# A change to a kernel

A Trainium2 kernel in raw Bass. Each change is traced through the code before it is run; then its result is given, and at the end why.

## The inputs

The reference program's inputs, by name, type and shape:

~~~text
x: float32 [2, 192, 64, 64]
L0_conv_w_qkv: float32 [576, 192]
L0_conv_b_qkv: float32 [576]
L0_conv_w_dw: float32 [576, 1, 3, 3]
L0_conv_b_dw: float32 [576]
L0_conv_w_proj: float32 [192, 192]
L0_conv_b_proj: float32 [192]
L0_conv_temperature: float32 [4, 1, 1]
L1_conv_ln_w: float32 [192]
L1_conv_ln_b: float32 [192]
L1_conv_Wq: float32 [192, 192]
L1_conv_Wk: float32 [192, 192]
L1_conv_Wv: float32 [192, 192]
L1_conv_w1: float32 [1]
L1_conv_w2: float32 [1]
~~~

## The kernel

This version passes the check below. Parts that the changes do not touch are left out, as marked.

~~~python
from contextlib import ExitStack
import concourse.bass as bass
from concourse import mybir
F32 = mybir.dt.float32
F16 = mybir.dt.float16
F32R = mybir.dt.float32r
ALU = mybir.AluOpType
ACT = mybir.ActivationFunctionType
AX_X = mybir.AxisListType.X
B, C, HH, WW = 2, 192, 64, 64
N = HH * WW
HEADS, HD = 4, 48
CT, CP = 2, 96
P = 128
HALF = 64
KR = HALF + HD
CH = 512
NCH = N // CH
KT = N // P
NB = 1024
NBL = N // NB
# ... lines 22 to 28 stand in the diff
MOVES = 16 * (4 + 4 + 2 + 4)
TILES_PAIR = 3
# ... lines 31 to 39 stand in the diff
    with ExitStack() as ctx:
        def sb(name, shape, dt=F32):
            return ctx.enter_context(nc.sbuf_tensor(name, shape, dt))
        def sem(name):
            return ctx.enter_context(nc.semaphore(name))
        NT = B * CT
        xin = sb("gn_x", [CP, NT, N])
        group = sb("gn_group", [CP, CP])
        stats = sb("gn_stats", [CP, NT, NCH, 6])
        mv = sb("gn_mv", [CP, NT, 2])
        mean = sb("gn_mean", [CP, NT])
        dev = sb("gn_dev", [CP, NT])
        var = sb("gn_var", [CP, NT])
        half = sb("gn_half", [CP, NT])
        y = sb("gn_y", [CP, NT])
# ... lines 55 to 65 left out
        with nc.Block() as block:
# ... lines 67 to 77 left out
            def _(pool):
# ... lines 79 to 81 left out
                pool.tensor_tensor(y[:, :], var[:, :], half[:, :], ALU.pow).then_inc(powed, 1)
# ... lines 83 to 89 left out
            def _(dve):
# ... lines 91 to 106 left out
                link(dve.tensor_tensor(dev[:, :], dev[:, :], dev[:, :], ALU.mult))
# ... lines 108 to 113 left out
                link(dve.scalar_tensor_tensor(out=t[:, :], in0=var[:, :], scalar=-0.5, in1=y[:, :], op0=ALU.mult, op1=ALU.mult))
                link(dve.tensor_tensor(t[:, :], t[:, :], y[:, :], ALU.mult))
                link(dve.scalar_tensor_tensor(out=y[:, :], in0=t[:, :], scalar=1.5, in1=y[:, :], op0=ALU.add, op1=ALU.mult))
                for i in range(NT):
                    dve.tensor_scalar(xin[:, i, :], xin[:, i, :], mean[:, i:i + 1], y[:, i:i + 1],
                                      ALU.subtract, ALU.mult).then_inc(z_made, 1)
class Uses:
    def __init__(self, base):
        self.base, self.n = base, 0
    def next(self):
        self.n += 1
        return self.base + self.n - 1, (self.n - 1) % 2
def layer0(nc, z_dram, w_qkv, vecs, temperature, consts, ss_dram, rn_dram, o_dram):
    with ExitStack() as ctx:
        def sb(name, shape, dt=F32):
            return ctx.enter_context(nc.sbuf_tensor(name, shape, dt))
        def psum(name, shape):
            return ctx.enter_context(nc.psum_tensor(name, shape, F32))
        def sem(name):
            return ctx.enter_context(nc.semaphore(name))
        ZS = 4
        z = sb("z", [CP, ZS, CT, CH])
        w = sb("w", [CP, TILES_PAIR, CT, P])
        vec = sb("vec", [P, TILES_PAIR, TAPS + 2])
        pad = sb("pad", [KR, PW, PW])
# ... lines 139 to 144 stand in the diff
        mhalf = sb("mhalf", [P, 2, KT])
        u = sb("u", [KR, NB])
        hi = sb("hi", [KR, 2, NB], F16)
        lo = sb("lo", [KR, 2, NB], F16)
        q_a = sb("q_a", [P, 2, N], F16)
        k_a = sb("k_a", [P, 2, N], F16)
        q_b = sb("q_b", [P, 2, N // 2], F16)
        k_b = sb("k_b", [P, 2, N], F16)
        vt = sb("vt", [P, 2, KT, HALF])
        prob = sb("prob", [P, PR, NB])
        acc_s = sb("acc_s", [P, CH])
        rden = sb("rden", [P, CH])
        o_s = sb("o_s", [P, 2, CH])
        ident = sb("ident", [P, P])
        ones_blk = sb("ones_blk", [P, P])
# ... lines 160 to 166 stand in the diff
        z_in = [sem(f"z_in{i}") for i in range(ZS)]
        w_in = [sem(f"w_in{i}") for i in range(TILES_PAIR)]
        const_in = sem("const_in")
        help_full = sem("help_full")
        help_free = sem("help_free")
        conv_op = sem("conv_op")
        sq_done = sem("sq_done")
        ss_out = sem("ss_out")
        ss_in = sem("ss_in")
        norm_asked = sem("norm_asked")
        powed = sem("powed")
        norm_op = sem("norm_op")
        rn_out = sem("rn_out")
        rn_in = sem("rn_in")
        unit_op = sem("unit_op")
        lo_done = sem("lo_done")
        split_in = [sem(f"split_in{i}") for i in range(2)]
        cur_set = sem("cur_set")
        scores = sem("scores")
        exped = sem("exped")
        pv_done = sem("pv_done")
        acc_free = sem("acc_free")
        o_op = sem("o_op")
        o_out = sem("o_out")
        o_stored = sem("o_stored")
# ... lines 192 to 197 stand in the diff
            @block.sync
            def _(sp):
                sp.dma_start(ident[:, :], consts["ident"]).then_inc(const_in, 16)
                sp.dma_start(ones_blk[:, :], consts["ones_blk"]).then_inc(const_in, 16)
                sp.dma_start(den_sel[:, :], consts["den_sel"]).then_inc(const_in, 16)
                sp.dma_start(temp[:, :], temperature.partition_broadcast(P)).then_inc(const_in, 16)
                def load_w(slot, tile):
                    sp.dma_start(w[:, slot, :, :].rearrange("p c (h o) -> p c h o", h=2)[:, :, :, 0:HD],
                                 w_qkv[tile]).then_inc(w_in[slot], 16)
                    for h in range(2):
                        sp.dma_start(vec[h * HALF:h * HALF + HD, slot, :], vecs[tile, h]).then_inc(w_in[slot], 16)
                def load_z(chunks, tile, batch, taken):
                    for c in chunks:
                        if taken is not None:
                            sp.wait_ge(help_full, taken + c % ZS)
                        sp.dma_start(z[:, c % ZS, :, :],
                                     z_dram[batch, :, c * CH:(c + 1) * CH].rearrange("(t p) n -> p t n", p=CP)
                                     ).then_inc(z_in[c % ZS], 16)
                def store_block(g, j):
                    sp.wait_ge(o_op, NBL * g + j + 2)
                    for h in range(2):
                        sp.dma_start(o_dram[g, :, j * NB + h * CH:j * NB + (h + 1) * CH],
                                     o_s[h * HALF:h * HALF + HD, j % 2, :]).then_inc(o_out, 16)
                    sp.wait_ge(o_out, 32 * (NBL * g + j + 1))
# ... lines 222 to 233 stand in the diff
                        sp.dma_start(sq[h * HALF:h * HALF + HD, :],
                                     rn_dram[h:h + 1, :].partition_broadcast(HD)).then_inc(rn_in, 16)
                def split_out(slot, k, scores_needed):
                    if scores_needed is not None:
                        sp.wait_ge(scores, scores_needed)
                    for c in range(4):
                        cols = slice(c * NB, (c + 1) * NB)
                        half = slice(c * CH, (c + 1) * CH)
                        sp.wait_ge(unit_op, 8 * k + 2 * c + 2)
                        for dst, src in ((q_a[0:HD], hi[0:HD]), (q_a[HD:2 * HD], hi[0:HD]), (k_a[0:HD], hi[HALF:KR]),
                                         (k_a[2 * HD:P], hi[HALF:HALF + REST])):
                            sp.dma_start(dst[:, slot, cols], src[:, c % 2, :]).then_inc(split_in[c % 2], 16)
                        for r in range(4):
                            sp.dma_start(k_b[r * REST:r * REST + TAIL, slot, cols], hi[HALF + REST:KR, c % 2, :]).then_inc(split_in[c % 2], 16)
                        sp.wait_ge(lo_done, 4 * k + c + 1)
                        for dst, src in ((k_a[HD:2 * HD], lo[HALF:KR]), (q_a[2 * HD:P], lo[0:REST])):
                            sp.dma_start(dst[:, slot, cols], src[:, c % 2, :]).then_inc(split_in[c % 2], 16)
                        for r in range(4):
                            sp.dma_start(q_b[r * REST:r * REST + TAIL, slot, half], lo[REST:HD, c % 2, (r % 2) * CH:(r % 2 + 1) * CH]
                                         ).then_inc(split_in[c % 2], 16)
                sp.sem_inc(o_stored, 2)
                sp.wait_ge(zero_set, 1)
                for t in range(TILES_PAIR):
                    load_w(t, t)
# ... lines 258 to 265 stand in the diff
                    base, g = USE_FIRST + i * USE_PAIR, 2 * i
                    if not last:
                        sp.wait_ge(conv_op, CONV_OPS * (3 * i + 2))
                        for t in range(2):
                            load_w(t, 3 * i + 3 + t)
# ... lines 271 to 277 stand in the diff
                    store_block(g, 2)
                    store_block(g, 3)
                    base, g = base + USE_EVEN, g + 1
                    if not last:
                        sp.wait_ge(conv_op, CONV_OPS * (3 * i + 3))
                        load_w(2, 3 * i + 5)
                        nxt = (i + 1) // 2
                        load_z(range(4), 3 * i + 3, nxt, base)
                        load_z(range(4, 8), 3 * i + 3, nxt, base + 1)
# ... lines 287 to 294 stand in the diff
                        split_out(0, g + 1, 2 * STEPS * g + 1)
                    store_block(g, 2)
                    store_block(g, 3)
                with sp.Fori(0, PAIRS - 1) as i:
                    pair(i, False)
                pair(PAIRS - 1, True)
            @block.gpsimd
            def _(pool):
# ... lines 303 to 308 stand in the diff
                pool.memset(vt[:, :, :, HD:HD + 1], 1.0).then_inc(vt_set, 1)
                def prepare(k, convs):
                    pool.wait_ge(conv_op, CONV_OPS * convs)
                    for c in range(4):
                        cols = slice(c * NB, (c + 1) * NB)
                        pool.tensor_tensor(sq[:, cols], qk[:, cols], qk[:, cols], ALU.mult).then_inc(sq_done, 1)
                    pool.wait_ge(norm_asked, k + 1)
                    pool.tensor_tensor(nry[:, :, :], nrm[:, :, :], mhalf[:, :, :], ALU.pow).then_inc(powed, 1)
                    for c in range(4):
# ... lines 318 to 323 stand in the diff
                    if not last:
                        prepare(2 * i + 2, 3 * i + 4)
                with pool.Fori(0, PAIRS - 1) as i:
                    pair(i, False)
                pair(PAIRS - 1, True)
            @block.scalar
            def _(act):
                def head(slot, g):
                    act.wait_ge(cur_set, g + 1)
                    for a in range(STEPS):
                        act.wait_ge(scores, 2 * (STEPS * g + a) + 2)
# ... lines 335 to 341 stand in the diff
                    head(1, 2 * i + 1)
                    head(0, 2 * i + 2)
                head(1, 2 * PAIRS - 1)
            @block.tensor
            def _(pe):
                def project(slot, tile, c, use):
                    n, bank = use
                    helper_free(n)
                    pe.wait_ge(z_in[c % ZS], 16 * (2 * tile + c // ZS + 1))
                    for t in range(CT):
                        ins = pe.matmul(ps_h[0:KR, bank, :], w[:, slot, t, 0:KR], z[:, c % ZS, t, :],
                                        start=(t == 0), stop=(t == CT - 1))
                    ins.then_inc(help_full, 1)
# ... lines 355 to 366 stand in the diff
                    for m4 in range(4):
                        m = q * 4 + m4
                        ins = pe.transpose(ps_h[:, bank, m4 * P:m4 * P + KR], vv[:, m * P:(m + 1) * P], ident[0:KR, 0:KR])
                    ins.then_inc(help_full, 1)
                def denominators(g, j, use):
                    n, bank = use
                    helper_free(n)
                    pe.wait_ge(acc_free, NBL * g + j + 3)
                    pe.matmul(ps_h[:, bank, :], den_sel[:, :], acc_s[:, :], start=True, stop=True).then_inc(help_full, 1)
                uses = Uses(0)
                pe.wait_ge(const_in, 16 * NCONST)
# ... lines 378 to 385 stand in the diff
                pe.wait_ge(conv_op, CONV_OPS * 2)
                for q in range(8):
                    transpose_v(q, uses.next())
                def score(slot, g, a):
                    if a == 0:
                        for c in range(2):
                            pe.wait_ge(split_in[c], MOVES * 2 * (g + 1))
                    for n in (a, a + 1):
                        j, m = n // KT, n % KT
                        pe.wait_ge(exped, STEPS * g + n + 1)
                        for h in range(2):
                            cols = slice(j * NB + h * CH, j * NB + (h + 1) * CH)
                            pe.matmul(ps_s[:, n % 2, h * CH:(h + 1) * CH], k_a[:, slot, m * P:(m + 1) * P],
                                      q_a[:, slot, cols], start=True, stop=False)
                    for n in (a, a + 1):
                        j, m = n // KT, n % KT
                        for h in range(2):
                            r = REST * (2 * (n % 2) + h)
                            pe.matmul(ps_s[:, n % 2, h * CH:(h + 1) * CH], k_b[r:r + TAIL, slot, m * P:(m + 1) * P],
                                      q_b[r:r + TAIL, slot, j * CH:(j + 1) * CH], start=False, stop=True).then_inc(scores, 1)
                def head(slot, g, base, prep, last=False):
                    uses = Uses(base)
                    def weigh(a):
                        j, m = a // KT, a % KT
                        pe.wait_ge(exped, STEPS * g + a + 3)
                        if m == 0:
                            pe.wait_ge(acc_free, NBL * g + j + 1)
                        for h in range(2):
                            ins = pe.matmul(ps_a[h * HALF:(h + 1) * HALF, j % 2, :], vt[:, slot, m, :],
                                            prob[:, a % PR, h * CH:(h + 1) * CH], start=(m == 0), stop=(m == KT - 1))
                        ins.then_inc(pv_done, 1)
                    for a in range(0, STEPS, 2):
                        if a + 2 < STEPS:
                            score(slot, g, a + 2)
                        elif not last:
                            score(1 - slot, g + 1, 0)
                        if a == 0:
                            pe.wait_ge(help_free, base - 1)
                        weigh(a)
                        weigh(a + 1)
                        for n in (a, a + 1):
                            j, m = n // KT, n % KT
                            prep(j, m, uses)
                            if j >= 1 and m == DEN_AT[j]:
                                denominators(g, j - 1, uses.next())
                    denominators(g, NBL - 1, uses.next())
                def even(i):
                    def prep(j, m, uses):
                        if j == 0 and m in range(3, 19, 2):
# ... lines 435 to 442 stand in the diff
                def odd(i, last):
                    def prep(j, m, uses):
                        if last:
                            return
                        if j == 0 and m in range(3, 19, 2):
# ... lines 448 to 455 stand in the diff
                            project(1, 3 * i + 4, m - 22, uses.next())
                        if j == 3 and m in range(16, 32, 2):
                            if m == 16:
                                pe.wait_ge(conv_op, CONV_OPS * (3 * i + 5))
                            transpose_v((m - 16) // 2, uses.next())
                    head(1, 2 * i + 1, USE_FIRST + i * USE_PAIR + USE_EVEN, prep, last)
                pe.wait_ge(help_free, USE_FIRST)
                score(0, 0, 0)
                with pe.Fori(0, PAIRS - 1) as i:
                    even(i)
                    odd(i, False)
                even(PAIRS - 1)
                odd(PAIRS - 1, True)
            @block.vector
            def _(dve):
                def full(n):
                    dve.wait_ge(help_full, n + 1)
                def evac_project(slot, c, use):
                    n, bank = use
                    full(n)
                    rows = slice(1 + c * ROWS, 1 + (c + 1) * ROWS)
                    dve.tensor_scalar(pad[:, rows, 1:WW + 1], ps_h[0:KR, bank, :].rearrange("p (r c) -> p r c", c=WW),
                                      vec[0:KR, slot, 0:1], None, ALU.add).then_inc(help_free, 1)
                def conv(slot, dst, tiles, n_free):
                    dve.wait_ge(help_free, n_free)
                    for tap in range(TAPS):
                        dy, dx = tap // 3, tap % 3
                        for h in range(2):
                            r0 = h * (HH // 2)
                            src = pad[:, r0 + dy:r0 + dy + HH // 2, dx:dx + WW]
                            out = dst[:, h * N // 2:(h + 1) * N // 2].rearrange("p (r c) -> p r c", c=WW)
                            if tap == 0:
                                ins = dve.tensor_scalar(out, src, vec[0:KR, slot, 1:2], vec[0:KR, slot, 10:11],
                                                        ALU.mult, ALU.add)
                            else:
                                dve.wait_ge(conv_op, CONV_OPS * tiles + 2 * tap + h - 1)
# ... lines 492 to 501 stand in the diff
                        dve.wait_ge(rn_out, 16 * k)
# ... lines 503 to 517 stand in the diff
                        cols = slice(c * NB, (c + 1) * NB)
                        if c >= 1:
                            dve.wait_ge(lo_done, 4 * k + c)
                        elif not (isinstance(k, int) and k == 0):
                            dve.wait_ge(lo_done, 4 * k)
                        for h in range(2):
                            r = slice(h * HALF, h * HALF + HD)
                            ins = dve.tensor_tensor(u[r, :], qk[r, cols], sq[r, cols], ALU.mult)
                        ins.then_inc(unit_op, 1)
                        dve.wait_ge(unit_op, 8 * k + 2 * c + 1)
                        if c >= 2 or not (isinstance(k, int) and k == 0):
                            dve.wait_ge(split_in[c % 2], MOVES * (2 * k + c // 2))
                        dve.tensor_copy(hi[:, c % 2, :], u[:, :]).then_inc(unit_op, 1)
                def evac_vt(slot, q, use):
                    n, bank = use
                    full(n)
                    dve.tensor_copy(vt[:, slot, q * 4:(q + 1) * 4, 0:HD],
                                    ps_h[:, bank, :].rearrange("p (m d) -> p m d", d=P)[:, :, slot * HALF:slot * HALF + HD]
                                    ).then_inc(help_free, 1)
                def set_cur(slot, g):
# ... lines 538 to 545 stand in the diff
                    dve.tensor_copy(acc_s[:, :], ps_a[:, j % 2, :]).then_inc(acc_free, 1)
                def finish(g, j, use):
                    n, bank = use
                    full(n)
                    dve.reciprocal(rden[:, :], ps_h[:, bank, :]).then_inc(help_free, 1)
                    dve.wait_ge(help_free, n + 1)
                    dve.wait_ge(o_stored, NBL * g + j + 1)
                    dve.tensor_tensor(o_s[:, j % 2, :], acc_s[:, :], rden[:, :], ALU.mult).then_inc(o_op, 1)
                dve.sem_inc(acc_free, 2)
                dve.sem_inc(o_op, 1)
                dve.wait_ge(const_in, 16 * NCONST)
                dve.tensor_scalar(tabs[:, :], temp[:, :], -1.0, None, ALU.mult).then_inc(vstep, 1)
# ... lines 558 to 578 stand in the diff
                norms(0)
                conv(1, vv, 1, 24)
                split(0)
                dve.wait_ge(vt_set, 2)
                for q in range(8):
                    evac_vt(0, q, uses.next())
                def even(i):
                    uses = Uses(USE_FIRST + i * USE_PAIR)
                    g = 2 * i
                    set_cur(1, g + 1)
                    dve.wait_ge(w_in[2], 48 * (i + 1))
                    for c in range(8):
                        evac_project(2, c, uses.next())
# ... lines 592 to 599 stand in the diff
                    split(g + 1)
                    copy_acc(g, 2)
                    finish(g, 2, uses.next())
                    dve.wait_ge(pv_done, STEPS * g + 1)
                    for q in range(8):
                        evac_vt(1, q, uses.next())
                    copy_acc(g, 3)
                    finish(g, 3, uses.next())
                def odd(i, last):
                    uses = Uses(USE_FIRST + i * USE_PAIR + USE_EVEN)
                    g = 2 * i + 1
                    if not last:
                        set_cur(0, g + 1)
                        dve.wait_ge(w_in[0], 48 * (i + 2))
                        for c in range(8):
                            evac_project(0, c, uses.next())
                        conv(0, qk, 3 * i + 3, uses.base + uses.n)
# ... lines 617 to 624 stand in the diff
                        v_uses = uses.base + uses.n
                    copy_acc(g, 1)
                    finish(g, 1, uses.next())
                    if not last:
                        norms(g + 1)
                        conv(1, vv, 3 * i + 4, v_uses)
                        split(g + 1)
                    copy_acc(g, 2)
                    finish(g, 2, uses.next())
                    if not last:
                        dve.wait_ge(pv_done, STEPS * g + 1)
                        for q in range(8):
                            evac_vt(0, q, uses.next())
                    copy_acc(g, 3)
                    finish(g, 3, uses.next())
# ... lines 640 to 644 left out
def layer1(nc, x, o_dram, weights, consts, m_dram, r_dram, res_dram, q_dram, out):
    with ExitStack() as ctx:
        def sb(name, shape, dt=F32, scope=None):
            return (scope or ctx).enter_context(nc.sbuf_tensor(name, shape, dt))
        def psum(name, shape):
            return ctx.enter_context(nc.psum_tensor(name, shape, F32))
        def sem(name):
            return ctx.enter_context(nc.semaphore(name))
        QB = 1024
        NQ = N // QB
# ... lines 655 to 662 left out
        gp = sb("gp", [P, CT, N])
        g = gp[0:CP, :, :]
        prob = [gp[:, s, :] for s in range(2)]
        vb = sb("vb", [P, N])
        rn = sb("rn", [P, N])
# ... lines 668 to 689 left out
        sums = sb("sums", [P, 2, NQ])
# ... lines 691 to 693 left out
        with ExitStack() as first:
            xg = sb("xg", [CP, CT, N], F32, first)
# ... lines 696 to 698 left out
        kst = sb("kst", [P, RT, N], F32R)
# ... lines 700 to 742 left out
        exped = sem("exped1")
# ... lines 744 to 760 left out
        with nc.Block() as block:
            @block.sync
            def _(sp):
# ... lines 764 to 771 left out
                def image(b):
# ... lines 773 to 820 left out
                    def load_q(row, s):
                        sp.wait_ge(s_full, b * USE + PRO + NQ * (row - 1))
                        sp.dma_start(qs[:, s, :, :].bitcast(F32), q_dram[:, bass.ds(row * P, P)].rearrange("(t p) n -> p t n", p=P)
                                     ).then_inc(qs_in[s], 16)
                    def load_res(row, s):
                        sp.wait_ge(ot_stored, RB * b + row + 1)
                        sp.dma_start(res[:, s, :, :], res_dram[b, :, bass.ds(row * P, P)].rearrange("(t p) n -> p t n", p=CP)
                                     ).then_inc(res_in[s], 16)
                    def store(row, s):
                        sp.wait_ge(t_free, TR + turn(b, row + 1, -1) + 1)
                        sp.dma_start(out[b, :, bass.ds(row * P, P)].rearrange("(t p) n -> p t n", p=CP),
# ... lines 832 to 852 left out
                for b in range(B):
                    image(b)
            @block.gpsimd
            def _(pool):
# ... lines 857 to 859 left out
                pool.tensor_tensor(mix[:, 6:7], mix[:, 5:6], mhalf[:, 0:1], ALU.pow).then_inc(powed, 1)
                for b in range(B):
                    pool.wait_ge(pow_asked, 2 * b + 2)
                    pool.tensor_tensor(gst[:, 3, :], gst[:, 2, :], mhalf[0:CP, 0:CT], ALU.pow).then_inc(powed, 1)
# ... lines 864 to 868 left out
                    pool.tensor_tensor(ty[:, :], tv[:, :], mhalf[:, :], ALU.pow).then_inc(powed, 1)
# ... lines 870 to 873 left out
                    def squares(row):
                        for c in range(NQ):
                            cols = slice(c * QB, (c + 1) * QB)
                            pool.wait_ge(relued, NQ * (RB * b + row) + c + 1)
                            pool.tensor_tensor(rn[:, cols], rn[:, cols], rn[:, cols], ALU.mult).then_inc(squared, 1)
# ... lines 879 to 881 left out
            def _(act):
                act.wait_ge(const_in, 16 * NCONST)
                act.activation(mix[:, 0:2], mixw[:, :], ACT.Exp).then_inc(mix_exp, 1)
                for b in range(B):
# ... lines 886 to 921 left out
                    def exp_piece(row, s, c):
                        if c == 0:
                            act.wait_ge(mx_op, 2 * (RB * b + row) + 2)
                        act.activation(prob[s][:, c * QB:(c + 1) * QB], vb[:, c * QB:(c + 1) * QB], ACT.Exp,
                                       bias=nbias[:, s:s + 1], scale=mix[:, 6:7],
                                       accum_out=sums[:, s, c:c + 1]).then_inc(exped, 1)
# ... lines 928 to 947 left out
            def _(pe):
# ... lines 949 to 956 left out
                for b in range(B):
# ... lines 958 to 1061 left out
            def _(dve):
# ... lines 1063 to 1073 left out
                mix_step(dve.reciprocal(mix[:, 3:4], mix[:, 2:3]))
                mix_step(dve.tensor_scalar(mix[:, 4:6], mix[:, 0:2], mix[:, 3:4], None, ALU.mult))
# ... lines 1076 to 1078 left out
                mix_step(dve.scalar_tensor_tensor(out=mtmp[:, 0:1], in0=mix[:, 5:6], scalar=-0.5, in1=mix[:, 6:7], op0=ALU.mult, op1=ALU.mult))
                mix_step(dve.tensor_tensor(mtmp[:, 1:2], mtmp[:, 0:1], mix[:, 6:7], ALU.mult))
                mix_step(dve.scalar_tensor_tensor(out=mix[:, 6:7], in0=mtmp[:, 1:2], scalar=1.5, in1=mix[:, 6:7], op0=ALU.add, op1=ALU.mult))
                mix_step(dve.tensor_tensor(mix[:, 7:8], mix[:, 5:6], mix[:, 6:7], ALU.mult))
                dve.wait_ge(f_full, 1)
                dve.tensor_scalar(wqk[:, :, :], ps_o[0:CP, 0:CT * C].rearrange("p (t c) -> p t c", t=CT), mix[0:CP, 7:8], None,
                                  ALU.mult).then_inc(wqk_set, 1)
                for b in range(B):
# ... lines 1087 to 1116 left out
                    stat_step(dve.tensor_tensor(gst[:, 1, :], gst[:, 1, :], gst[:, 1, :], ALU.mult))
# ... lines 1118 to 1122 left out
                    stat_step(dve.scalar_tensor_tensor(out=gst[:, 4, :], in0=gst[:, 2, :], scalar=-0.5, in1=gst[:, 3, :],
                                                       op0=ALU.mult, op1=ALU.mult))
                    stat_step(dve.tensor_tensor(gst[:, 4, :], gst[:, 4, :], gst[:, 3, :], ALU.mult))
                    dve.scalar_tensor_tensor(out=gst[:, 3, :], in0=gst[:, 4, :], scalar=1.5, in1=gst[:, 3, :],
                                             op0=ALU.add, op1=ALU.mult).then_inc(g_ready, 1)
                    dve.wait_ge(g_ready, b + 1)
                    for t in range(CT):
                        dve.tensor_scalar(g[:, t, :], xg[:, t, :], gst[:, 0, t:t + 1], gst[:, 3, t:t + 1],
                                          ALU.subtract, ALU.mult).then_inc(g_made, 1)
# ... lines 1132 to 1150 left out
                    dve.scalar_tensor_tensor(out=tt[:, :], in0=tv[:, :], scalar=-0.5, in1=ty[:, :],
                                             op0=ALU.mult, op1=ALU.mult).then_inc(tok, 1)
                    dve.wait_ge(tok, TOK * b + 1)
                    dve.tensor_tensor(tt[:, :], tt[:, :], ty[:, :], ALU.mult).then_inc(tok, 1)
                    dve.wait_ge(tok, TOK * b + 2)
                    dve.scalar_tensor_tensor(out=ty[:, :], in0=tt[:, :], scalar=1.5, in1=ty[:, :],
                                             op0=ALU.add, op1=ALU.mult).then_inc(tok, 2)
# ... lines 1158 to 1169 left out
                    for c in range(NCH):
                        cols = slice(c * CH, (c + 1) * CH)
                        for t in range(CT):
                            dve.scalar_tensor_tensor(out=g[:, t, cols], in0=g[:, t, cols], scalar=pvec[:, t, 1:2],
                                                     in1=rn[0:CP, cols], op0=ALU.mult, op1=ALU.mult).then_inc(ln_op, 1)
# ... lines 1175 to 1180 left out
                    def take_piece(row, s, c):
                        dve.wait_ge(s_full, b * USE + PRO + NQ * row + c + 1)
                        if b or not isinstance(row, int) or row:
                            dve.wait_ge(exped, NQ * (RB * b + row - 1) + c + 1)
                        dve.tensor_scalar(vb[:, c * QB:(c + 1) * QB], ps_s[:, c % 2, :], 1.0, None, ALU.mult, ALU.max,
                                          accum_out=mx[:, s, c:c + 1]).then_inc(s_free, 1)
                    def maximum(row, s):
# ... lines 1188 to 1190 left out
                        dve.tensor_scalar(nbias[:, s:s + 1], nbias[:, s:s + 1], mix[:, 6:7], None, ALU.mult).then_inc(mx_op, 1)
                    def coefficient(row, s):
                        at = 3 * (RB * b + row)
                        dve.wait_ge(exped, NQ * (RB * b + row) + NQ)
                        dve.tensor_reduce(coef[:, s:s + 1], sums[:, s, :], AX_X, ALU.add).then_inc(c_op, 1)
                        dve.wait_ge(c_op, at + 1)
                        dve.reciprocal(coef[:, s:s + 1], coef[:, s:s + 1]).then_inc(c_op, 1)
                        dve.wait_ge(c_op, at + 2)
                        dve.tensor_scalar(coef[:, s:s + 1], coef[:, s:s + 1], mix[:, 4:5], None, ALU.mult).then_inc(c_op, 1)
                        dve.wait_ge(c_op, at + 3)
                    def combine(row, s, c):
                        cols = slice(c * QB, (c + 1) * QB)
                        dve.wait_ge(squared, NQ * (RB * b + row) + c + 1)
                        dve.scalar_tensor_tensor(out=prob[s][:, cols], in0=prob[s][:, cols], scalar=coef[:, s:s + 1],
                                                 in1=rn[:, cols], op0=ALU.mult, op1=ALU.add).then_inc(p_made, 1)
# ... lines 1206 to 1256 left out
def build(nc, a, out):
    consts = {k: a[k] for k in ("group", "mean", "ident", "ones_blk", "den_sel")}
    z_dram = nc.dram_tensor("z_scratch", [B, C, N], F32, kind="Internal").ap()
    ss_dram = nc.dram_tensor("ss_scratch", [2, N], F32, kind="Internal").ap()
    rn_dram = nc.dram_tensor("rn_scratch", [2, N], F32, kind="Internal").ap()
    o_dram = nc.dram_tensor("o_scratch", [B * HEADS, HD, N], F32, kind="Internal").ap()
    m_dram = nc.dram_tensor("m_scratch", [1, N], F32, kind="Internal").ap()
    r_dram = nc.dram_tensor("r_scratch", [1, N], F32, kind="Internal").ap()
    res_dram = nc.dram_tensor("res_scratch", [B, C, N], F32, kind="Internal").ap()
    q_dram = nc.dram_tensor("q_scratch", [4 * C, N], F32, kind="Internal").ap()
    group_norm_and_store(nc, a["x"], consts, z_dram)
    layer0(nc, z_dram, a["w_qkv"], a["vecs"], a["temperature"], consts, ss_dram, rn_dram, o_dram)
    o_by_image = o_dram.rearrange("(b h) d n -> b (h d) n", b=B)
    layer1(nc, a["x"], o_by_image, {k: a[k] for k in ("wp", "wq", "wk", "wv", "pvec", "mix")}, consts, m_dram, r_dram,
           res_dram, q_dram, out)
def kernel(x, L0_conv_w_qkv, L0_conv_b_qkv, L0_conv_w_dw, L0_conv_b_dw, L0_conv_w_proj, L0_conv_b_proj,
# ... lines 1273 to 1288 left out
    temperature = np.asarray(L0_conv_temperature).reshape(1, HEADS)
# ... lines 1290 to 1292 left out
    block_of = np.where(rows % HALF < HD, rows // HALF, -1)
    inputs = {
        "x": np.asarray(x).reshape(B, C, N),
# ... lines 1296 to 1307 left out
        "ones_blk": ((block_of[:, None] == block_of[None, :]) & (block_of[:, None] >= 0)).astype(f),
        "den_sel": (rows[:, None] == (rows[None, :] // HALF) * HALF + HD).astype(f),
# ... lines 1310 to 1316 left out
    out = nc.dram_tensor("out", [B, C, N], F32, kind="ExternalOutput").ap()
    build(nc, aps, out)
    result = run_bass_kernel_spmd(nc, [arrays], core_ids=[0])
    return result.results[0]["out"].reshape(B, C, HH, WW)
~~~

## The check

Each version is built for the chip and then run in the instruction-level simulator with its race detector on. The run must end, and the outputs must be finite and agree with the reference within bounds. A version can fail by a data race, a semaphore race, a deadlock, NaN or inf, wrong values, a read of memory that it has not written, or a refusal by the build. The simulator fills memory that was never written with NaN and refuses most reads of bytes that still belong to an earlier tile. The race detector takes semaphore waits and drains, with what follows from them, as order. Queue order serves between TensorE's matmuls and transposes, except in the row-tile case below; on another engine it does not order a compute instruction's write after an earlier compute instruction's read, whatever the distance. It also counts as data races, when nothing orders them, two engines on one PSUM bank and 32-partition quadrant, reads included; two matmuls from different row tiles of one tiling mode into one bank and quadrant; and two Pool instructions in which different Q7 cores both read or both write the same 16 partitions, the cores being counted from each operand's start partition. A wait on an engine's compute instruction covers its earlier compute instructions. Most reads of SBUF or PSUM bytes last written under another tensor's name are refused, padding included.

## Change 1, to the kernel above

~~~diff
--- before.py
+++ after.py
@@ -22,7 +22,8 @@
 ROWS = CH // WW
 TAPS = 9
 PW = WW + 2
-SPLIT = 4096.0
+SPLIT = 256.0
+ROOT = 16.0
 SAFE = 60.0
 REST = P - 2 * HD
 TAIL = HD - REST
@@ -31,9 +32,10 @@
 PR = 4
 PAIRS = B * HEADS // 2
 CONV_OPS = 2 * TAPS
-USE_FIRST = 8 + 8 + 8 + 8
-USE_EVEN = 8 + 8 + 8 + 4
-USE_ODD = 8 + 8 + 8 + 8 + 4
+SUM_M = 32
+USE_FIRST = 8 + 2 + 8 + 8
+USE_EVEN = 8 + 2 + 8 + 4
+USE_ODD = 8 + 2 + 8 + 8 + 4
 USE_PAIR = USE_EVEN + USE_ODD
 DEN_AT = {1: 12, 2: 4, 3: 4}
 def group_norm_and_store(nc, x, consts, z_dram):
@@ -139,6 +141,7 @@
         qk = sb("qk", [KR, N])
         vv = sb("vv", [KR, N])
         sq = sb("sq", [KR, N])
+        ss = sb("ss", [P, 2, CH])
         nrm = sb("nrm", [P, 2, KT])
         nry = sb("nry", [P, 2, KT])
         nrt = sb("nrt", [P, 2, KT])
@@ -160,7 +163,11 @@
         den_sel = sb("den_sel", [P, P])
         temp = sb("temp", [P, B * HEADS])
         tabs = sb("tabs", [P, B * HEADS])
-        cur = sb("cur", [P, 2, 2])
+        half_t = sb("half_t", [P, B * HEADS])
+        root = sb("root", [P, B * HEADS])
+        alpha = sb("alpha", [P, B * HEADS, 2])
+        cura = sb("cura", [P, 2])
+        cur = sb("cur", [P, 2])
         ps_s = psum("ps_s", [P, 2, NB])
         ps_a = psum("ps_a", [P, 2, CH])
         ps_h = psum("ps_h", [P, 2, CH])
@@ -192,6 +199,8 @@
         zero_set = sem("zero_set")
         vt_set = sem("vt_set")
         vstep = sem("vstep")
+        root_asked = sem("root_asked")
+        rooted = sem("rooted")
         STEPS = NBL * KT
         NCONST = 4
         with nc.Block() as block:
@@ -222,12 +231,14 @@
                     sp.sem_inc(o_stored, 1)
                 def sums_out(free_needed, k):
                     sp.wait_ge(help_free, free_needed)
-                    for h in range(2):
-                        sp.dma_start(ss_dram[h:h + 1, :], sq[h * HALF:h * HALF + 1, :]).then_inc(ss_out, 16)
-                    sp.wait_ge(ss_out, 32 * k + 32)
+                    for q in range(2):
+                        for h in range(2):
+                            sp.dma_start(ss_dram[h:h + 1, q * N // 2:(q + 1) * N // 2].rearrange("o (c n) -> (o c) n", c=4),
+                                         ss[h * (SUM_M - 1)::SUM_M, q, :]).then_inc(ss_out, 16)
+                    sp.wait_ge(ss_out, 64 * k + 64)
                     sp.dma_start(nrm[:, :, :], ss_dram.rearrange("h (p t) -> p h t", p=P)).then_inc(ss_in, 16)
                 def norms_out(k):
-                    sp.wait_ge(norm_op, 4 * k + 4)
+                    sp.wait_ge(norm_op, 5 * k + 5)
                     sp.dma_start(rn_dram.rearrange("h (p t) -> p h t", p=P), nry[:, :, :]).then_inc(rn_out, 16)
                     sp.wait_ge(rn_out, 16 * k + 16)
                     for h in range(2):
@@ -258,8 +269,8 @@
                 load_z(range(4), 0, 0, None)
                 load_z(range(4, 8), 0, 0, 1)
                 load_z(range(4), 1, 0, 5)
-                sums_out(16, 0)
-                load_z(range(4, 8), 1, 0, 17)
+                sums_out(10, 0)
+                load_z(range(4, 8), 1, 0, 11)
                 norms_out(0)
                 split_out(0, 0, None)
                 def pair(i, last):
@@ -271,7 +282,7 @@
                     load_z(range(4), 3 * i + 2, i // 2, base - 11)
                     load_z(range(4, 8), 3 * i + 2, i // 2, base + 1)
                     store_block(g, 0)
-                    sums_out(base + 17, g + 1)
+                    sums_out(base + 11, g + 1)
                     store_block(g, 1)
                     norms_out(g + 1)
                     split_out(1, g + 1, 2 * STEPS * g + 1)
@@ -287,8 +298,8 @@
                         load_z(range(4), 3 * i + 4, nxt, base + 5)
                     store_block(g, 0)
                     if not last:
-                        sums_out(base + 17, g + 1)
-                        load_z(range(4, 8), 3 * i + 4, nxt, base + 18)
+                        sums_out(base + 11, g + 1)
+                        load_z(range(4, 8), 3 * i + 4, nxt, base + 12)
                     store_block(g, 1)
                     if not last:
                         norms_out(g + 1)
@@ -303,6 +314,7 @@
                 pool.memset(w[:, :, :, :], 0.0)
                 pool.memset(vec[:, :, :], 0.0).then_inc(zero_set, 1)
                 pool.memset(pad[:, :, :], 0.0).then_inc(zero_set, 1)
+                pool.memset(half_t[:, :], 0.5)
                 pool.memset(mhalf[:, :, :], -0.5).then_inc(zero_set, 1)
                 pool.memset(vt[:, :, :, HD:HALF], 0.0).then_inc(vt_set, 1)
                 pool.wait_ge(vt_set, 1)
@@ -318,6 +330,8 @@
                         pool.wait_ge(unit_op, 8 * k + 2 * c + 2)
                         pool.tensor_tensor(lo[:, c % 2, :], u[:, :], hi[:, c % 2, :], ALU.subtract).then_inc(lo_done, 1)
                 pool.wait_ge(zero_set, 3)
+                pool.wait_ge(root_asked, 1)
+                pool.tensor_tensor(root[:, :], root[:, :], half_t[:, :], ALU.pow).then_inc(rooted, 1)
                 prepare(0, 1)
                 def pair(i, last):
                     prepare(2 * i + 1, 3 * i + 3)
@@ -335,7 +349,7 @@
                         if a >= PR or not isinstance(g, int) or g > 0:
                             act.wait_ge(pv_done, STEPS * g + a - PR + 1)
                         act.activation(prob[:, a % PR, :], ps_s[:, a % 2, :], ACT.Exp,
-                                       bias=cur[:, slot, 1:2], scale=cur[:, slot, 0:1]).then_inc(exped, 1)
+                                       bias=cur[:, slot:slot + 1], scale=1.0 / SPLIT).then_inc(exped, 1)
                 act.sem_inc(exped, 2)
                 head(0, 0)
                 with act.Fori(0, PAIRS - 1) as i:
@@ -355,12 +369,14 @@
                 def helper_free(n):
                     if not isinstance(n, int) or n >= 2:
                         pe.wait_ge(help_free, n - 1)
-                def sums(c, k, use):
+                def sums(q, k, use):
                     n, bank = use
                     helper_free(n)
-                    pe.wait_ge(sq_done, 4 * k + c // 2 + 1)
-                    pe.matmul(ps_h[0:KR, bank, :], ones_blk[0:KR, 0:KR], sq[:, c * CH:(c + 1) * CH],
-                              start=True, stop=True).then_inc(help_full, 1)
+                    pe.wait_ge(sq_done, 4 * k + 2 * q + 2)
+                    for c in range(4):
+                        ins = pe.matmul(ps_h[c * SUM_M:(c + 1) * SUM_M, bank, :], ones_blk[0:KR, HALF - SUM_M + 1:HALF + 1],
+                                        sq[:, (4 * q + c) * CH:(4 * q + c + 1) * CH], start=True, stop=True)
+                    ins.then_inc(help_full, 1)
                 def transpose_v(q, use):
                     n, bank = use
                     helper_free(n)
@@ -378,8 +394,8 @@
                 pe.wait_ge(w_in[0], 48)
                 for c in range(8):
                     project(0, 0, c, uses.next())
-                for c in range(8):
-                    sums(c, 0, uses.next())
+                for q in range(2):
+                    sums(q, 0, uses.next())
                 pe.wait_ge(w_in[1], 48)
                 for c in range(8):
                     project(1, 1, c, uses.next())
@@ -435,8 +451,8 @@
                             if m == 3:
                                 pe.wait_ge(w_in[2], 48 * (i + 1))
                             project(2, 3 * i + 2, (m - 3) // 2, uses.next())
-                        if j == 1 and m in range(14, 30, 2):
-                            sums((m - 14) // 2, 2 * i + 1, uses.next())
+                        if j == 1 and m in (18, 22):
+                            sums((m - 18) // 4, 2 * i + 1, uses.next())
                         if j == 3 and m in range(8, 24, 2):
                             transpose_v((m - 8) // 2, uses.next())
                     head(0, 2 * i, USE_FIRST + i * USE_PAIR, prep)
@@ -448,8 +464,8 @@
                             if m == 3:
                                 pe.wait_ge(w_in[0], 48 * (i + 2))
                             project(0, 3 * i + 3, (m - 3) // 2, uses.next())
-                        if j == 1 and m in range(14, 22):
-                            sums(m - 14, 2 * i + 2, uses.next())
+                        if j == 1 and m in (18, 20):
+                            sums((m - 18) // 2, 2 * i + 2, uses.next())
                         if j == 1 and m in range(22, 30):
                             if m == 22:
                                 pe.wait_ge(w_in[1], 48 * (i + 2))
@@ -492,10 +508,10 @@
                                 ins = dve.scalar_tensor_tensor(out=out, in0=src, scalar=vec[0:KR, slot, 1 + tap:2 + tap],
                                                                in1=out, op0=ALU.mult, op1=ALU.add)
                             ins.then_inc(conv_op, 1)
-                def evac_sums(c, use):
+                def evac_sums(q, use):
                     n, bank = use
                     full(n)
-                    dve.tensor_copy(sq[:, c * CH:(c + 1) * CH], ps_h[0:KR, bank, :]).then_inc(help_free, 1)
+                    dve.tensor_copy(ss[:, q, :], ps_h[:, bank, :]).then_inc(help_free, 1)
                 def norms(k):
                     dve.wait_ge(ss_in, 16 * k + 16)
                     if not (isinstance(k, int) and k == 0):
@@ -503,15 +519,17 @@
                     dve.tensor_scalar(nrm[:, :, :], nrm[:, :, :], 1e-24, None, ALU.max).then_inc(norm_asked, 1)
                     dve.wait_ge(norm_asked, k + 1)
                     dve.wait_ge(powed, k + 1)
+                    dve.tensor_copy(cura[:, :], alpha[:, bass.ds(k, 1), :].rearrange("p o h -> p (o h)"))
                     dve.scalar_tensor_tensor(out=nrt[:, :, :], in0=nrm[:, :, :], scalar=-0.5, in1=nry[:, :, :],
                                              op0=ALU.mult, op1=ALU.mult).then_inc(norm_op, 1)
-                    dve.wait_ge(norm_op, 4 * k + 1)
+                    dve.wait_ge(norm_op, 5 * k + 1)
                     dve.tensor_tensor(nrt[:, :, :], nrt[:, :, :], nry[:, :, :], ALU.mult).then_inc(norm_op, 1)
-                    dve.wait_ge(norm_op, 4 * k + 2)
+                    dve.wait_ge(norm_op, 5 * k + 2)
                     dve.scalar_tensor_tensor(out=nry[:, :, :], in0=nrt[:, :, :], scalar=1.5, in1=nry[:, :, :],
                                              op0=ALU.add, op1=ALU.mult).then_inc(norm_op, 1)
-                    dve.wait_ge(norm_op, 4 * k + 3)
-                    dve.tensor_scalar(nry[:, :, :], nry[:, :, :], SPLIT, None, ALU.mult).then_inc(norm_op, 1)
+                    dve.wait_ge(norm_op, 5 * k + 3)
+                    for h in range(2):
+                        dve.tensor_scalar(nry[:, h, :], nry[:, h, :], cura[:, h:h + 1], None, ALU.mult).then_inc(norm_op, 1)
                 def split(k):
                     dve.wait_ge(rn_in, 32 * k + 32)
                     for c in range(4):
@@ -538,8 +556,7 @@
                     dve.wait_ge(vstep, 4)
                     if not (isinstance(g, int) and g == 0):
                         dve.wait_ge(exped, STEPS * (g - 1) + 3)
-                    dve.tensor_copy(cur[:, slot, 0:1], temp[:, bass.ds(g, 1)])
-                    dve.tensor_copy(cur[:, slot, 1:2], tabs[:, bass.ds(g, 1)]).then_inc(cur_set, 1)
+                    dve.tensor_copy(cur[:, slot:slot + 1], tabs[:, bass.ds(g, 1)]).then_inc(cur_set, 1)
                 def copy_acc(g, j):
                     dve.wait_ge(pv_done, STEPS * g + KT * (j + 1))
                     dve.wait_ge(o_op, NBL * g + j + 1)
@@ -558,21 +575,28 @@
                 dve.wait_ge(vstep, 1)
                 dve.tensor_tensor(tabs[:, :], tabs[:, :], temp[:, :], ALU.max).then_inc(vstep, 1)
                 dve.wait_ge(vstep, 2)
+                dve.tensor_scalar(root[:, :], tabs[:, :], 1e-30, None, ALU.max).then_inc(root_asked, 1)
                 dve.tensor_scalar(tabs[:, :], tabs[:, :], -1.0, SAFE, ALU.mult, ALU.add).then_inc(vstep, 1)
                 dve.wait_ge(vstep, 3)
-                dve.tensor_scalar(tabs[:, :], tabs[:, :], 0.0, None, ALU.min)
-                dve.tensor_scalar(temp[:, :], temp[:, :], 1.0 / (SPLIT * SPLIT), None, ALU.mult).then_inc(vstep, 1)
+                dve.tensor_scalar(tabs[:, :], tabs[:, :], 0.0, None, ALU.min).then_inc(vstep, 1)
                 set_cur(0, 0)
                 dve.memset(u[:, :], 0.0).then_inc(vstep, 1)
                 dve.wait_ge(vstep, 5)
+                dve.wait_ge(rooted, 1)
+                dve.tensor_scalar(alpha[:, :, 1], root[:, :], ROOT, None, ALU.mult)
+                dve.reciprocal(root[:, :], root[:, :]).then_inc(vstep, 1)
+                dve.wait_ge(vstep, 6)
+                dve.scalar_tensor_tensor(out=alpha[:, :, 0], in0=temp[:, :], scalar=SPLIT / ROOT, in1=root[:, :],
+                                         op0=ALU.mult, op1=ALU.mult).then_inc(vstep, 1)
+                dve.wait_ge(vstep, 7)
                 dve.wait_ge(zero_set, 2)
                 uses = Uses(0)
                 dve.wait_ge(w_in[0], 48)
                 for c in range(8):
                     evac_project(0, c, uses.next())
                 conv(0, qk, 0, 8)
-                for c in range(8):
-                    evac_sums(c, uses.next())
+                for q in range(2):
+                    evac_sums(q, uses.next())
                 dve.wait_ge(w_in[1], 48)
                 for c in range(8):
                     evac_project(1, c, uses.next())
@@ -592,8 +616,8 @@
                     conv(2, qk, 3 * i + 2, uses.base + uses.n)
                     copy_acc(g, 0)
                     finish(g, 0, uses.next())
-                    for c in range(8):
-                        evac_sums(c, uses.next())
+                    for q in range(2):
+                        evac_sums(q, uses.next())
                     copy_acc(g, 1)
                     finish(g, 1, uses.next())
                     norms(g + 1)
@@ -617,8 +641,8 @@
                     copy_acc(g, 0)
                     finish(g, 0, uses.next())
                     if not last:
-                        for c in range(8):
-                            evac_sums(c, uses.next())
+                        for q in range(2):
+                            evac_sums(q, uses.next())
                         dve.wait_ge(w_in[1], 48 * (i + 2))
                         for c in range(8):
                             evac_project(1, c, uses.next())
~~~

### Trace

1. The diff, in order:
   - Constants: `SPLIT` 4096 to 256, `ROOT`, `SUM_M = 32`; `USE_FIRST` 26, `USE_EVEN` 22, `USE_ODD` 30, so `USE_PAIR` is 52.
   - Buffers: new `ss`, `half_t`, `root`, `alpha`, `cura`; `cur` loses a dimension. Semaphores: new `root_asked`, `rooted`.
   - SP: `sums_out` stores from `ss` with four DMAs; `norms_out` waits `5 * k + 5`; help counts shift (10, 11, `base + 11`, `base + 12`).
   - Pool: memset of `half_t`; one pow on `root`.
   - ACT: immediate scale, bias from `cur`.
   - PE: `sums` packs four matmuls into one `ps_h` bank; new `prep` slots.
   - DVE: `evac_sums` copies to `ss`; `norms` multiplies by `cura`; `set_cur` copies once; setup computes `root` and `alpha`; loops over `q`.

2. PE `sums`. The stationary operand is `ones_blk[0:KR, 33:65]`, 32 columns. Column 33 belongs to block 0, columns 48 to 63 are zero, and column 64 is block 1. Row 0 of each output quadrant is therefore block 0's sum and row 31 is block 1's. Outputs start at partitions 0, 32, 64 and 96 in one bank. Does this collide? All four contract rows 0 to 111, one row tile, and each `start=True` clears only its own quadrant. The Trainium skill's PSUM page allows different column tiles disjoint partitions of one bank. The bank is fully written (4 x 32 = 128), so the 128-partition copy reads no unwritten word.

3. `sq` reaches the PE at `sq_done >= 4k + 2q + 2`. For q=0 the matmuls read columns 0 to 2047, which are Pool pieces 0 and 1, count 4k+2. For q=1 it is 4k+4. Closed by that wait.

4. `ss[h * 31::32, q, :]` gives partitions 0, 32, 64, 96 or 31, 63, 95, 127, four rows of 512. The DRAM side is 2048 split into c=4 rows of 512, in the same column order. Four DMAs give 64, and the wait is `64 * k + 64`. The next write of `ss` comes after `norms(k)`, which waits `ss_in`, itself issued after that `ss_out` wait. `rn_dram` is written into `sq` only after `norm_op`, which follows the evacuation and so the PE reads. Closed.

5. `norms`: the increments are three, then two for `h`, making 5 per k, matching `5 * k + 5`. `cura` is written before the first of them and read after `5 * k + 3`, a wait that covers it. Its next write follows a `split` that waited on `rn_in`, hence on `norm_op`. Closed.

6. Scaling: the q factor is temp·16/root and the k factor 16·root. Their product is 256·temp, and the exponential multiplies by 1/256, so the scores are right. `half_t` is set before the `mhalf` memset that makes `zero_set` 3, and Pool waits for 3. `root` is written by DVE before `root_asked`, and DVE reads it after `rooted`. Closed.

7. Setup order on DVE. After `wait_ge(vstep, 2)`:
   - `dve.tensor_scalar(root[:, :], tabs[:, :], 1e-30, None, ALU.max).then_inc(root_asked, 1)` reads all of `tabs`.
   - `dve.tensor_scalar(tabs[:, :], tabs[:, :], -1.0, SAFE, ALU.mult, ALU.add).then_inc(vstep, 1)` writes all of `tabs`.

   Does anything order that write after the read? The last wait, `vstep >= 2`, is met by the earlier max, before the read issues. No wait on `root_asked` or drain stands between, and DVE's later `rooted` wait comes too late. By the check's terms, DVE queue order does not order a write after an earlier read. The two accesses overlap on every byte of `tabs`. This is an unordered pair.

8. The same shape recurs. `dve.tensor_scalar(alpha[:, :, 1], root[:, :], ROOT, None, ALU.mult)` reads `root`, and the next line, `dve.reciprocal(root[:, :], root[:, :]).then_inc(vstep, 1)`, overwrites it. The wait before both is `rooted >= 1`; `vstep >= 6` comes after both. The read carries no increment at all. This is a second unordered pair.

9. Does surrounding code leave such pairs open as well? `split` rewrites `u` only after `lo_done`, and Pool's subtract had waited for the `hi` copy through `unit_op`. `finish` rewrites `rden` after `copy_acc` waited on `o_op`, incremented by the previous reader. Those reads are covered by waits; the two new pairs are not.

10. Help counts at the start. PE order is project 0 to 7, sums 8 and 9, project 10 to 17, transposes 18 to 25; DVE takes them in that order. `sums_out(10, 0)` matches ten evacuations. After tile 1 is evacuated, `help_free` is 8 + 2 + 8 = 18. The next DVE lines are unchanged: `norms(0)` and `conv(1, vv, 1, 24)`, and `conv` begins with `dve.wait_ge(help_free, n_free)`. Can 24 be reached? Every `help_free` increment shown is on DVE (`evac_project`, `evac_sums`, `evac_vt`, `finish`), and the remaining ones come after this wait. PE meanwhile waits `conv_op >= CONV_OPS * 2`, which needs this conv. DVE blocks at 18 for ever: a certain hang, if the run gets there.

11. Remaining places. The bases 26, 22 and 52 are even, so banks alternate consistently. In `odd`, uses 0-7 are projects, 8 is denominators 0 at m=12, and 9 and 10 are sums at m=18 and 20, then projects from 11. `base + 11` frees through use 10, and DVE takes the same order. In `even`, `base + 11` also follows both sums. `cur` is written after the `exped` wait, and its bias column is filled by `set_cur`.

12. Ranking. The `tabs` pair in step 7 lies in DVE's first few instructions, before any projection, and no schedule supplies an order. The `root` pair follows soon after. The hang in step 10 is equally certain but is met only after two projections, a convolution and `norms(0)`. With the race detector on during the run, the forecast is a data race on `tabs` first. The hang is the alternative if that same-engine pair were not reported.

Verdict before the run: it fails with a data race (chance of passing: 2 in 100).

### Result

The version deadlocked.

~~~text
DeadlockException: Deadlock detected!
simulate(): machine quiescent with 25 timeline(s) still parked — deadlock:
  core 0 I-1045: parked on SemWait { wait: SyncWait { sync_type: semaphore, id: 131, ant_name: Some("unit_op"), wait_mode: sem_ge_imm, wait_value: Some(2), wait_reg: None }, receive_overhead_ns: 35 }
  core 0 I-1147: parked on SemWait { wait: SyncWait { sync_type: semaphore, id: 136, ant_name: Some("scores"), wait_mode: sem_ge_imm, wait_value: Some(2), wait_reg: None }, receive_overhead_ns: 8 }
  core 0 I-228: parked on SemWait { wait: SyncWait { sync_type: semaphore, id: 131, ant_name: Some("unit_op"), wait_mode: sem_ge_imm, wait_value: Some(2), wait_reg: None }, receive_overhead_ns: 0 }
  core 0 I-4324: parked on SemWait { wait: SyncWait { sync_type: semaphore, id: 122, ant_name: Some("conv_op"), wait_mode: sem_ge_imm, wait_value: Some(36), wait_reg: None }, receive_overhead_ns: 12 }
[cut]
~~~

## Trying a fix

Step 10 of the trace found this fault. `unit_op` 2 is the split wait of SP and Pool, `scores` 2 is ACT's and `conv_op` 36 is PE's; all lie behind `conv(1, vv, 1, 24)`, whose own wait falls in the cut part. Steps 7 and 8 name pairs mended too.

~~~diff
--- before.py
+++ after.py
@@ -577,4 +577,5 @@
                 dve.wait_ge(vstep, 2)
                 dve.tensor_scalar(root[:, :], tabs[:, :], 1e-30, None, ALU.max).then_inc(root_asked, 1)
+                dve.wait_ge(root_asked, 1)
                 dve.tensor_scalar(tabs[:, :], tabs[:, :], -1.0, SAFE, ALU.mult, ALU.add).then_inc(vstep, 1)
                 dve.wait_ge(vstep, 3)
@@ -584,10 +585,11 @@
                 dve.wait_ge(vstep, 5)
                 dve.wait_ge(rooted, 1)
-                dve.tensor_scalar(alpha[:, :, 1], root[:, :], ROOT, None, ALU.mult)
+                dve.tensor_scalar(alpha[:, :, 1], root[:, :], ROOT, None, ALU.mult).then_inc(vstep, 1)
+                dve.wait_ge(vstep, 6)
                 dve.reciprocal(root[:, :], root[:, :]).then_inc(vstep, 1)
-                dve.wait_ge(vstep, 6)
+                dve.wait_ge(vstep, 7)
                 dve.scalar_tensor_tensor(out=alpha[:, :, 0], in0=temp[:, :], scalar=SPLIT / ROOT, in1=root[:, :],
                                          op0=ALU.mult, op1=ALU.mult).then_inc(vstep, 1)
-                dve.wait_ge(vstep, 7)
+                dve.wait_ge(vstep, 8)
                 dve.wait_ge(zero_set, 2)
                 uses = Uses(0)
@@ -602,5 +604,5 @@
                     evac_project(1, c, uses.next())
                 norms(0)
-                conv(1, vv, 1, 24)
+                conv(1, vv, 1, 18)
                 split(0)
                 dve.wait_ge(vt_set, 2)
~~~

Eight projections, two sums and eight projections free 18 uses, so the convolution starts; the later counts derive from `uses` or follow the new bases. The waits on `root_asked` and `vstep` 6 order both overwrites after their reads, and the later `vstep` counts become 7 and 8. The main risk is a second fault that the hang hid, in the packed sums, the loops or the numerics; the recounted help uses show none. Chance of passing: 85 in 100.

The patched version passed the check.

The pass confirms that 18 clears the hang and leaves the convolution its full cover of the second tile's evacuations. The waits at the `tabs` and `root` pairs are more order than the hang needed: DVE stops there for its own reads. The pass does not prove them necessary. The change is kept whole; the patched version was not run on a chip.

## Why change 1 failed

The deciding rule comes from the code: a wait cannot ask for more increments than can precede it, and an engine that alone supplies a semaphore cannot be rescued by another. Before the change the literal 24 equalled the 8 + 8 + 8 evacuations in front of it. The new 18 is again exactly the number issued, so the wait still covers every write of `pad` by the second tile. A chip would hang too (not run); the Trainium skill's page on debugging hangs lists unsatisfiable semaphore waits as a cause.

The trace in hindsight. Step 10 had the right arithmetic; step 12 went wrong by ranking it second: "the forecast is a data race on `tabs` first". Steps 7 and 8 had called the pairs unordered by the check's terms, and step 12 took it that a report would come before the hang. The run got beyond both pairs, which stand in front of the first projection on DVE, and ended in the deadlock without a race report. Nothing printed explains that, and the patched version, which orders both pairs, cannot show whether they would have been reported. Neither run settles anything about them on a chip.

Step 9's contrast, that "the two new pairs are not" covered, therefore did not predict the result. The code showed beforehand one fault that needs no reading of detector rules: 18 increments against a wait for 24. That certainty deserved the first place, with the pairs kept as a doubt.

To carry over. When a change alters how many increments a loop gives a cumulative semaphore, recount every literal threshold on it, including those on lines the diff leaves alone: here `USE_FIRST`, `sums_out(10, 0)` and the 11 in `load_z(range(4, 8), 1, 0, 11)` were updated, and `conv(1, vv, 1, 24)` was not. Treat a wait that no remaining increment can meet as a certain hang if the run gets there, and name it beside any suspicion that depends on how the detector treats same-engine order.
